# A change to a kernel

A Trainium2 kernel in Tile for eight cores. Each change is traced through the code before it is run; then its result is given, and at the end why.

## The inputs

From the reference program:

~~~python
kernel_name = 'mk_macaron_d2_jaxref_r8_5f0de3'
~~~

The reference program's inputs, by name, type and shape, before any split over the cores:

~~~text
L0_attn_tokens: bfloat16 [4, 512, 128]
L0_attn_norm_w: bfloat16 [128]
L0_attn_Wq: bfloat16 [128, 1024]
L0_attn_Wkv: bfloat16 [128, 2048]
L0_attn_Wout: bfloat16 [1024, 128]
L0_attn_Wg: bfloat16 [128, 16]
L0_ffn_W1: bfloat16 [512, 128]
L0_ffn_b1: bfloat16 [512]
L0_ffn_W2: bfloat16 [128, 512]
L0_ffn_b2: bfloat16 [128]
L1_attn_ln_gamma: bfloat16 [128]
L1_attn_ln_beta: bfloat16 [128]
L1_attn_w_qkv: bfloat16 [3072, 128]
L1_attn_w_out: bfloat16 [128, 1024]
L1_attn_b_out: bfloat16 [128]
L1_ffn_Wg: bfloat16 [128, 8]
L1_ffn_bg: bfloat16 [8]
L1_ffn_W1: bfloat16 [8, 128, 512]
L1_ffn_W2: bfloat16 [8, 512, 128]
L1_ffn_W3: bfloat16 [8, 128, 512]
~~~

## The kernel

This version passes the check below. Parts that the changes do not touch are left out, as marked.

~~~python
import concourse.bass as bass
from concourse import mybir
from concourse.libnrt import (
    PhysicalAddress,
    get_dma_mask_from_physical,
    logical_to_physical_core_id,
)
from concourse.kernels.custom_comms.operand import DstId, remote_transfer
F32 = mybir.dt.float32
F16 = mybir.dt.float16
I32 = mybir.dt.int32
BF16 = mybir.dt.bfloat16
ACT = mybir.ActivationFunctionType
OP = mybir.AluOpType
AX = mybir.AxisListType
BATCH = ("core_a", "core_b")
def input_shard_spec():
    return {
        "L0_attn_tokens": (BATCH, "hbm", None),
        "L0_attn_Wq": (None, "hbm"),
        "L0_attn_Wg": (None, "hbm"),
        "L0_attn_Wout": ("hbm", None),
        "L1_attn_w_out": (None, "hbm"),
    }
def _phys(arm, rank):
    lg = arm.logical % 128
    return logical_to_physical_core_id(
        lg - lg % 8 + rank, arm.node_id_4 & 1, trn_type="TRN2"
    )
def _bits(mask):
    return [e for e in range(16) if mask >> e & 1]
class K:
    def __init__(self, tc, ins, outs):
        self.tc, self.nc, self.ins, self.out = tc, tc.nc, ins, outs[0]
        self.bg, self.credit, self.need = [], 0.0, 0.0
    def tick(self, dt=None):
        self.credit = 0.0 if dt is None else self.credit + dt
        while self.bg and (dt is None or self.credit >= self.need):
            self.credit -= self.need
            try:
                self.need = next(self.bg[0]) or 0.0
            except StopIteration:
                self.bg.pop(0)
                self.need = 0.0
        if not self.bg:
            self.credit = self.need = 0.0
    def drain(self):
        self.tick()
    def pair_exchange(self, cc, sem, send, recv):
        tc = self.tc
        for arm in tc.SwitchCoreId([mybir.EngineType.Pool], n=256):
            me = arm.pa.phys
            rank = arm.logical % 8
            par = rank % 2
            taken = 0
            transfers = []
            for s in range(2):
                dst = _phys(arm, rank - par + s)
                free = _bits(get_dma_mask_from_physical(me, dst) & ~taken)[:8]
                assert len(free) == 8
                mask = sum(1 << e for e in free)
                taken |= mask
                pa = PhysicalAddress.from_phys(dst)
                transfers.append(
                    remote_transfer(
                        dst_ids=[DstId(rid=pa.rid, pnc=pa.pnc)],
                        dma_engine_mask=mask,
                        remote_sem=sem.sem,
                        src=send(s),
                        dst=recv[:, par, :],
                    )
                )
            cc.remote_dma_fused(transfers)
        cc.wait_inc(sem, 16, acquire=[recv[:]])
    def gather_to_zero(self, cc, sem, src, recv):
        tc = self.tc
        n = {}
# ... lines 78 to 94 left out
    def S(self, dt=F32):
        return self.pp.tile([128, 2, 512 if dt == F32 else 1024], dt, name="ps_S", tag="S", bufs=3)
    def o(self, dt=F32):
        return self.pp.tile([128, 512 if dt == F32 else 1024], dt, name="ps_o", tag="o", bufs=2)
    def t(self, shape, dt, name, j, bufs=1):
        return self.wk.tile(shape, dt, name=f"{name}{j}", bufs=bufs)
    def stats(self, x, c, j, act):
        nc = self.nc
        st = self.t([128, 6], F32, "ln_st", j)
        mv = self.t([128, 2], F32, "ln_mv", j)
        r = self.t([128, 1], F32, "ln_r", j)
        nc.vector.bn_stats(st[:], x[:])
        nc.vector.bn_aggr(mv[:], st[:])
        if act:
            nc.scalar.activation(r[:], mv[:, 1:2], ACT.Ln, bias=self.eps[c][:])
            nc.scalar.activation(r[:], r[:], ACT.Exp, scale=-0.5)
            return mv, r
        F, B = 0.703952253, 2.38924456
        al = (0.5 * F**3) ** 0.25
        v = self.t([128, 2], F32, "ln_v", j)
        y = self.t([128, 2], F32, "ln_y", j)
        a = self.t([128, 2], F32, "ln_a", j)
        nc.vector.tensor_scalar(v[:, 0:1], mv[:, 1:2], c, None, OP.add)
        nc.vector.tensor_scalar(v[:, 1:2], mv[:, 1:2], c, al, OP.add, OP.mult)
        nc.vector.tensor_scalar(
            y[:, 0:1].bitcast(I32), v[:, 0:1].bitcast(I32), -0.5, float(0x5F1FFFF9), OP.mult, OP.add
        )
        nc.vector.scalar_tensor_tensor(a[:, 0:1], y[:, 0:1], y[:, 0:1], v[:, 1:2], OP.mult, OP.mult)
        nc.vector.scalar_tensor_tensor(y[:, 1:2], a[:, 0:1], al * B, y[:, 0:1], OP.subtract, OP.mult)
        nc.vector.scalar_tensor_tensor(a[:, 1:2], y[:, 1:2], y[:, 1:2], v[:, 1:2], OP.mult, OP.mult)
        nc.vector.scalar_tensor_tensor(r[:], a[:, 1:2], al**3 * 3.0 / F**2, y[:, 1:2], OP.subtract, OP.mult)
        return mv, r
    def normed(self, x, c, j, act):
        mv, r = self.stats(x, c, j, act)
        xh = self.t([128, 128], F16, "xh", j)
        self.nc.vector.tensor_scalar(xh[:], x[:], mv[:, 0:1], r[:], OP.subtract, OP.mult)
        return xh, mv, r
    def xpose(self, xh):
        p = self.o(F16)
        self.nc.tensor.transpose(p[:, 0:128], xh[:], self.id16[:])
        return p
    def ffn(self, x, x_new, j, act):
        nc = self.nc
        xb = self.t([128, 128], F32, "ffn_xb", j)
        nc.gpsimd.tensor_tensor(xb[:], x[:], self.hb2[:], OP.add)
        xh, _, _ = self.normed(x, 1e-5, j, act)
        yield 1.7
        pt = self.xpose(xh)
        yield 0.4
        xT = self.t([128, 128], F16, "xT", j)
        nc.vector.tensor_copy(xT[:], pt[:, 0:128])
        p = self.o()
        for c in range(4):
            nc.tensor.matmul(
                p[:, c * 128 : (c + 1) * 128], self.b1p[:, c * 128 : (c + 1) * 128], self.e0[:],
                start=c == 0, stop=False, skip_group_check=True,
            )
        yield 0.4
        for c in range(4):
            nc.tensor.matmul(
                p[:, c * 128 : (c + 1) * 128], self.q1T[:, c * 128 : (c + 1) * 128], xT[:],
                start=False, stop=True, skip_group_check=True,
            )
        yield 0.5
        h = self.t([128, 4, 128], F16, "ffn_h", j)
        hf = h[:].rearrange("p c t -> p (c t)")
        nc.scalar.activation(hf[:, 0:256], p[:, 0:256], ACT.Relu)
        nc.vector.tensor_scalar(hf[:, 256:512], p[:, 256:512], 0.0, None, OP.max)
        yield 0.7
        y = self.o()
        for c in range(4):
            nc.tensor.matmul(y[:, 0:128], h[:, c, :], self.q2T[:, c, :], start=c == 0, stop=c == 3)
        yield 0.5
        nc.vector.tensor_tensor(x_new[:], y[:, 0:128], xb[:], OP.add)
        yield 0.1
    def attn_in(self, cc, sem, x, c, gamma, beta, post, xnT, j, act):
        nc = self.nc
        xh, _, _ = self.normed(x, c, j, act)
        yield 1.7
        pt = self.xpose(xh)
        yield 0.4
        mine = self.t([128, 128], F16, "xmine", j)
        nc.vector.tensor_scalar(
            mine[:], pt[:, 0:128], gamma, post if beta is None else beta, OP.mult, OP.mult if beta is None else OP.add
        )
        self.pair_exchange(cc, sem, lambda s: mine[:], xnT)
        yield
    def proj(self, A, w):
        nc = self.nc
        xw = A.xnT[w][:].rearrange("p r t -> p (r t)")
        for t in range(2):
            p = self.S()
            for i in range(2):
                c = 2 * t + i
                nc.tensor.matmul(p[:, i, 0:256], A.wq(c), xw, start=True, stop=True)
                nc.tensor.matmul(p[:, i, 256:512], A.wk(c), xw, start=True, stop=True)
            for i in range(2):
                c = 2 * t + i
                eng = nc.scalar.copy if i == 0 else nc.vector.tensor_copy
                eng(A.qk[c][:, :, w * 256 : w * 256 + 256], p[:, i, :].rearrange("p (s q) -> p s q", s=2))
            yield
        p = self.S()
        for i in range(2):
            nc.tensor.matmul(p[:, i, :], A.xnT[w][:, i, :], A.wv, start=True, stop=True)
        for i in range(2):
            eng = nc.scalar.copy if i == 0 else nc.vector.tensor_copy
            eng(self.v[:, 2 * i + w, :, 0:64], p[:, i, :].rearrange("p (h e) -> p h e", h=8))
        if A.wg is not None:
            p = self.o()
            for i in range(2):
                nc.tensor.matmul(
                    p[:, i * 8 : (i + 1) * 8], A.xnT[w][:, i, :], A.wg, start=True, stop=True
                )
            nc.scalar.activation(A.eg[w][:].rearrange("p a b -> p (a b)"), p[:, 0:16], ACT.Exp, scale=-1.0)
            nc.vector.tensor_scalar(A.eg[w][:], A.eg[w][:], 1.0, None, OP.add)
        yield
    C0 = 2.0**-23 * 1e-5 / (1.0 + 2.0**-23)
    ORDER = [0, 2, 1, 3]
    def attn(self, A):
        nc, wk = self.nc, self.wk
        POS = {t: i for i, t in enumerate(self.ORDER)}
# ... lines 216 to 219 left out
        N = len(slots)
# ... lines 221 to 224 left out
        def at(i):
            return slots[i] if 0 <= i < N else None
        def width(sl):
            return sum(len(ks) for _, _, ks, _ in sl[2]) * 128
        for s in range(N + 6):
            s1, s2 = at(s), at(s - 2)
            if s1:
                _, c, segs = s1
                q, k = A.qk[c][:, 0, :], A.qk[c][:, 1, :]
                P1 = self.S()
                for g, (qt, base, ks, dg) in enumerate(segs):
                    for hb, r in ((0, lo), (1, hi)):
                        rhs = k[r, 0 : len(ks) * 128]
# ... lines 238 to 243 left out
                for g, (qt, base, ks, dg) in enumerate(segs):
                    d = base + dg * 128
                    for hb, r, h0 in halves:
                        nc.tensor.matmul(
                            P1[:, hb, d + h0 * 64 : d + h0 * 64 + 64], self.mB2[r, h0, :], self.idb[r, r],
                            start=False, stop=True, skip_group_check=True,
                        )
                for g, (qt, base, ks, dg) in enumerate(segs):
                    nc.vector.tensor_reduce(m[:, s, g, :], P1[:, :, base : base + len(ks) * 128], AX.X, OP.max)
            if s2:
                _, c, segs = s2
                q, k = A.qk[c][:, 0, :], A.qk[c][:, 1, :]
                P2 = self.S()
                first = True
                for qt, base, ks, dg in segs:
                    for i, kt in enumerate(ks):
                        for hb, r in ((0, lo), (1, hi)):
                            nc.tensor.matmul(
# ... lines 262 to 274 left out
                for g, (qt, base, ks, dg) in enumerate(segs):
                    for hb in range(2):
                        nc.tensor.matmul(
                            P2[:, hb, base : base + len(ks) * 128].rearrange("p (b t) -> p b t", t=128),
                            m[:, s - 2, g, hb : hb + 1].to_broadcast([128, 128]),
                            self.negid[:].unsqueeze(1).to_broadcast([128, len(ks), 128]),
                            start=False, stop=True, skip_group_check=True,
                        )
                n = width(s2)
                P = self.t([128, 2, 512], BF16, "P", 0, bufs=5)
                nc.scalar.activation(P[:, :, 0:n], P2[:, :, 0:n], ACT.Exp, scale=0.125)
                Pt[s - 2] = P
            s3 = at(s - 3)
            if s3 and (s3[0] == 0 or s3[2][0][0] == 3):
                w, c, _ = s3
                group = [s - 3] if w == 0 else [s - 4, s - 3]
                o = self.o()
                ov = o[:, 0:260].rearrange("p (q h e) -> p q h e", q=2, h=2)
                qi = 0
                for g in group:
                    P = Pt.pop(g)
# ... lines 296 to 326 left out
            if s5 and s5[1] == 3 and (s5[0] == 0 or s5[2][0][0] == 3):
                w = s5[0]
                po = self.o()
                for i in range(2):
                    for c in range(4):
                        nc.tensor.matmul(
                            po[:, i * 128 : (i + 1) * 128], oT[w][:, c, i, :], A.wo[:, c, :],
                            start=c == 0, stop=c == 3,
                        )
                nc.vector.tensor_copy(A.part[w][:].rearrange("p r d -> p (r d)"), po[:, 0:256])
                self.pair_exchange(A.cc, A.sems[w], lambda i, w=w: A.part[w][:, i, :], A.recv[w])
                if w == 0:
                    self.bg.append(A.after(0))
            yield s
    def join(self, A, xa, xo, w):
        nc = self.nc
        yield 2.2
        t = self.t([128, 128], F32, "jn", w)
        nc.vector.tensor_tensor(t[:], xa[:], A.recv[w][:, 0, :], OP.add)
        nc.vector.tensor_tensor(xo[:], t[:], A.recv[w][:, 1, :], OP.add)
        yield
    def moe_head(self, x, M, j, act):
        nc = self.nc
        xh, mv, r = self.normed(x, 1e-5, j, act)
        X = self.t([128, 128], F32, "moeX", j)
        nc.gpsimd.tensor_scalar(X[:], x[:], mv[:, 0:1], r[:], OP.subtract, OP.mult)
        nc.gpsimd.tensor_scalar(X[:], X[:], 0.5, None, OP.mult)
        M.base = self.t([128, 128], F32, "moe_base", j)
        nc.gpsimd.tensor_tensor(M.base[:], X[:], x[:], OP.add)
        yield 1.7
        pt = self.xpose(xh)
        yield 0.4
        xT = self.t([128, 128], F16, "xT", j)
        nc.vector.tensor_copy(xT[:], pt[:, 0:128])
        yield 0.4
        lg = self.o()
        nc.tensor.matmul(lg[:, 0:8], self.e0[:], self.bgp[:], start=True, stop=False)
        nc.tensor.matmul(lg[:, 0:8], xT[:], self.mwg[:], start=False, stop=True)
        yield 0.4
        srt = self.t([128, 8], F32, "srt", j)
        idx = self.t([128, 8], mybir.dt.uint32, "idx", j)
        dl = self.t([128, 1], F32, "dl", j)
        th = self.t([128, 1], F32, "th", j)
        nc.vector.max(srt[:], lg[:, 0:8])
        nc.vector.tensor_tensor(dl[:], srt[:, 1:2], srt[:, 0:1], OP.subtract)
        if act:
            nc.scalar.activation(th[:], dl[:], ACT.Exp)
        else:
            nc.scalar.activation(th[:], dl[:], ACT.Tanh, scale=0.5)
        nc.vector.max_index(idx[:], srt[:], lg[:, 0:8])
# ... lines 377 to 380 left out
        )
        yield 0.9
        w12 = self.t([128, 2], F32, "w12", j)
        G = self.t([128, 8], F32, "moeG", j)
        W = self.t([128, 8], F16, "moeW", j)
        if act:
            nc.vector.tensor_scalar(w12[:, 0:1], th[:], 1.0, None, OP.add)
            nc.vector.scalar_tensor_tensor(G[:], eq[:, 1, :], th[:], eq[:, 0, :], OP.mult, OP.add)
            nc.vector.reciprocal(w12[:, 1:2], w12[:, 0:1])
            nc.vector.tensor_scalar(W[:], G[:], w12[:, 1:2], None, OP.mult)
        else:
            nc.vector.tensor_scalar(w12[:, 0:1], th[:], -0.5, 0.5, OP.mult, OP.add)
            nc.vector.tensor_scalar(w12[:, 1:2], th[:], 0.5, 0.5, OP.mult, OP.add)
# ... lines 394 to 396 left out
        M.xs = self.t([128, 8, 128], F16, "xs", j)
# ... lines 398 to 409 left out
    def moe_loop(self, M, x_new, j, last_silu=None):
        nc = self.nc
        y = None
        hs = {}
        for e in range(10):
            if e < 8:
                p = self.S()
                for i, wt in enumerate((self.mw1, self.mw3)):
                    for c in range(4):
                        nc.tensor.matmul(
                            p[:, i, c * 128 : (c + 1) * 128], wt[:, e, c::4], M.xs[:, e, :], start=True, stop=True
                        )
                sl = self.t([128, 512], BF16, "moe_s", 0, bufs=2)
                nc.scalar.activation(sl[:], p[:, 0, :], ACT.Silu)
                h = self.t([128, 4, 128], BF16, "moe_h", 0, bufs=3)
                nc.vector.tensor_tensor(h[:].rearrange("p c t -> p (c t)"), p[:, 1, :], sl[:], OP.mult)
                hs[e] = h
                if e == 7 and last_silu:
                    last_silu()
            if e >= 2:
                if y is None:
                    y = self.o()
                h = hs.pop(e - 2)
                for c in range(4):
                    nc.tensor.matmul(
                        y[:, 0:128], h[:, c, :], self.mw2[:, e - 2, c, :], start=(e == 2 and c == 0),
                        stop=(e == 9 and c == 3),
                    )
            yield
        nc.vector.scalar_tensor_tensor(x_new[:], y[:, 0:128], 0.5, M.base[:], OP.mult, OP.add)
        yield
    def quantize(self, w, s, tag):
        nc, wk = self.nc, self.wk
        p = self.S()[:, 0, :]
        nc.tensor.matmul(p[:, 0:1], self.ones32[:], s[:], start=True, stop=True)
        thr = wk.tile([128, 2], F32, name="qt" + tag)
        nc.vector.tensor_scalar(thr[:, 0:1], p[:, 0:1], 0.5 / 65536.0, 0.5e-5, OP.mult, OP.add)
        nc.vector.tensor_scalar(thr[:, 1:2], p[:, 0:1], -0.5 / 65536.0, -0.5e-5, OP.mult, OP.add)
        neg = wk.tile([128, 512], BF16, name="qn" + tag)
        nc.vector.tensor_scalar(neg[:], w[:], thr[:, 1:2], None, OP.is_lt)
        q = wk.tile([128, 512], BF16, name="qq" + tag)
        nc.vector.scalar_tensor_tensor(q[:], w[:], thr[:, 0:1], neg[:], OP.is_gt, OP.subtract)
        return q
    def transpose4(self, dst, src, scale=None, eng="s"):
        nc = self.nc
        p = self.S(BF16)
        for c in range(4):
            nc.tensor.transpose(p[:, 0, c * 128 : (c + 1) * 128], src[:, c * 128 : (c + 1) * 128], self.idb[:])
        if eng == "s":
            nc.scalar.mul(dst, p[:, 0, 0:512], 1.0 if scale is None else scale)
        else:
            nc.vector.tensor_scalar(dst, p[:, 0, 0:512], 1.0 if scale is None else scale, None, OP.mult)
    def run(self):
        tc, nc, ins = self.tc, self.nc, self.ins
        from contextlib import ExitStack
        from types import SimpleNamespace as NS
        E = mybir.EngineType
        with ExitStack() as st:
            self.cp = cp = st.enter_context(tc.tile_pool(name="const", bufs=1))
            self.wk = st.enter_context(tc.tile_pool(name="work", bufs=1))
            self.pp = st.enter_context(tc.psum_pool(name="psum", bufs=1))
            def load(eng, shape, src, name):
                t = cp.tile(shape, BF16, name=name)
                eng.dma_start(t[:], src)
                return t
            w1 = cp.tile([128, 512], BF16, name="w1")
# ... lines 476 to 478 left out
            xin = cp.tile([128, 2, 128], BF16, name="xin")
            nc.sync.dma_start(xin[:], ins["L0_attn_tokens"][0, :, :].rearrange("(j p) d -> p j d", j=2))
            w2 = load(nc.sync, [128, 512], ins["L0_ffn_W2"][:, :], "w2")
            b2b = load(nc.sync, [128, 128], ins["L0_ffn_b2"][:].unsqueeze(0).to_broadcast([128, 128]), "b2b")
            self.b1p = cp.tile([128, 512], BF16, name="b1p")
            nc.gpsimd.memset(self.b1p[:], 0.0)
            nc.scalar.dma_start(self.b1p[0:1, :], ins["L0_ffn_b1"][:].unsqueeze(0))
            def col(name):
                t = load(nc.scalar, [128, 1], ins[name][:].unsqueeze(1), name + "_b")
                f = cp.tile([128, 1], F32, name=name + "_f")
                return t, f
            cols = [col(n) for n in ("L0_attn_norm_w", "L1_attn_ln_gamma", "L1_attn_ln_beta")]
            normw, gamma, beta = (f for _, f in cols)
            pid = nc.sync.partition_id()
            off = (pid % 2) * 512
            wq0 = load(nc.sync, [128, 512], ins["L0_attn_Wq"][:, :], "wq0")
            wk0 = load(nc.sync, [128, 512], ins["L0_attn_Wkv"][:, bass.ds(off, 512)], "wk0")
            wv0 = load(nc.sync, [128, 512], ins["L0_attn_Wkv"][:, bass.ds(off + 1024, 512)], "wv0")
            wg0 = load(nc.scalar, [128, 8], ins["L0_attn_Wg"][:, :], "wg0")
            wo0 = load(nc.scalar, [128, 4, 128], ins["L0_attn_Wout"][:, :].rearrange("(c p) d -> p c d", p=128), "wo0")
            self.mwg = load(nc.scalar, [128, 8], ins["L1_ffn_Wg"][:, :], "mwg")
            self.bgp = cp.tile([128, 8], BF16, name="bgp")
            nc.gpsimd.memset(self.bgp[:], 0.0)
            nc.scalar.dma_start(self.bgp[0:1, :], ins["L1_ffn_bg"][:].unsqueeze(0))
            bob = load(nc.scalar, [128, 128], ins["L1_attn_b_out"][:].unsqueeze(0).to_broadcast([128, 128]), "bob")
            wqkv1 = cp.tile([128, 3, 512], BF16, name="wqkv1")
            for s in range(3):
                nc.sync.dma_start(
                    wqkv1[:, s, :].rearrange("p (c d) -> p c d", c=4),
                    ins["L1_attn_w_qkv"][bass.ds(off + s * 1024, 512), :].rearrange("(c p) d -> p c d", p=128),
                )
            wo1 = load(nc.sync, [128, 512], ins["L1_attn_w_out"][:, :], "wo1")
            self.mw1 = cp.tile([128, 8, 512], BF16, name="mw1")
            self.mw3 = cp.tile([128, 8, 512], BF16, name="mw3")
            self.mw2 = cp.tile([128, 8, 4, 128], BF16, name="mw2")
            def bulk(g):
                e = slice(g * 2, g * 2 + 2)
                for t in (self.mw1, self.mw3):
                    nc.gpsimd.memset(t[:, g * 2, 0:2], 0.0)
                nc.gpsimd.memset(self.mw2[:, g * 2, 0, 0:2], 0.0)
                nc.sync.dma_start(self.mw1[:, e, :], ins["L1_ffn_W1"][e, :, :].rearrange("e d h -> d e h"))
                nc.sync.dma_start(self.mw3[:, e, :], ins["L1_ffn_W3"][e, :, :].rearrange("e d h -> d e h"))
                nc.sync.dma_start(
                    self.mw2[:, e, :, :], ins["L1_ffn_W2"][e, :, :].rearrange("e (p c) d -> p e c d", c=4)
                )
            self.ones32 = cp.tile([128, 128], F32, name="ones32")
            nc.vector.memset(self.ones32[:], 1.0)
            id32 = cp.tile([128, 128], F32, name="id32")
# ... lines 527 to 530 left out
            self.id16 = cp.tile([128, 128], F16, name="id16")
            self.idb = cp.tile([128, 128], BF16, name="idb")
            self.negid = cp.tile([128, 128], BF16, name="negid")
# ... lines 534 to 536 left out
            for c in (1e-5, self.C0):
                self.eps[c] = cp.tile([128, 1], F32, name=f"eps{len(self.eps)}")
                nc.vector.memset(self.eps[c][:], c)
            self.e0 = cp.tile([128, 128], BF16, name="e0")
            nc.gpsimd.memset(self.e0[:], 0.0)
            nc.gpsimd.memset(self.e0[0:1, :], 1.0)
            self.hb2 = cp.tile([128, 128], F32, name="hb2")
# ... lines 544 to 547 left out
            self.maskA = cp.tile([128, 128], BF16, name="maskA")
# ... lines 549 to 553 left out
            self.maskB = cp.tile([128, 128], BF16, name="maskB")
# ... lines 555 to 559 left out
            self.mA2 = cp.tile([128, 2, 128], BF16, name="mA2")
            self.mB2 = cp.tile([128, 2, 128], BF16, name="mB2")
            for dst, src in ((self.mA2, self.maskA), (self.mB2, self.maskB)):
                for p in range(2):
                    for h in range(2):
                        nc.scalar.dma_start(dst[p * 64 : p * 64 + 64, h, :], src[h * 64 : h * 64 + 64, :])
            self.v = cp.tile([128, 4, 8, 65], F16, name="v")
            nc.gpsimd.memset(self.v[:, :, :, 64:65], 1.0)
            f16x = lambda n: [cp.tile([128, 2, 128], F16, name=f"{n}_{w}") for w in range(2)]
            f32x = lambda n: [cp.tile([128, 2, 128], F32, name=f"{n}_{w}") for w in range(2)]
# ... lines 570 to 572 left out
            recvF = [cp.tile([128, 8, 128], BF16, name=f"recvF{w}") for w in range(2)]
# ... lines 574 to 583 left out
            def pair(n):
                return [cp.tile([128, 128], F32, name=f"x{n}_{w}") for w in range(2)]
            def weave(*gens):
                gens = list(gens)
                while gens:
                    for g in list(gens):
                        try:
                            next(g)
                        except StopIteration:
                            gens.remove(g)
            def seq(*gens):
                for g in gens:
                    yield from g
            st.enter_context(tc.manual_schedule(engines={E.PE, E.DVE, E.Activation}))
            nc.scalar.preload_act_table_set("natural_log_exp_and_others")
            x0, x1, x2, x3, x4, x4b, x5 = (pair(n) for n in ("0", "1", "2", "3", "4", "4b", "5"))
            for w in range(2):
                nc.vector.tensor_copy(x0[w][:], xin[:, w, :])
            qs = [self.wk.tile([128, 1], F32, name=f"qs{i}") for i in range(2)]
            for i, w in enumerate((w1, w2)):
                nc.vector.tensor_reduce(qs[i][:], w[:], AX.X, OP.add, apply_absolute_value=True)
            q1 = self.quantize(w1, qs[0], "1")
            self.q1T = cp.tile([128, 512], BF16, name="q1T")
            self.transpose4(self.q1T[:], q1)
            ffn0 = [self.ffn(x0[w], x1[w], w, True) for w in range(2)]
            for _ in range(2):
                for g in ffn0:
                    next(g)
            q2 = self.quantize(w2, qs[1], "2")
            self.q2T = cp.tile([128, 4, 128], BF16, name="q2T")
            for _ in range(1):
                for g in ffn0:
                    next(g)
            self.transpose4(self.q2T[:].rearrange("p c d -> p (c d)"), q2, 0.5)
            A0 = NS(
                xnT=xnT[0], wq=lambda c: wq0[:, c * 128 : (c + 1) * 128], wk=lambda c: wk0[:, c * 128 : (c + 1) * 128],
                wv=wv0[:], wo=wo0, wg=wg0[:], part=part[0], recv=recv[0], cc=cc, sems=sems[2:4],
                qk=[self.t([128, 2, 512], F16, "qk", c) for c in range(4)],
                eg=[self.t([128, 2, 8], F32, "eg", w) for w in range(2)],
            )
            g0 = [
                seq(ffn0[w], self.attn_in(cc, sems[w], x1[w], self.C0, normw[:], None, (1.0 + 2.0**-23) ** -0.5, xnT[0][w], w, True))
                for w in range(2)
            ]
            weave(*g0)
            self.iota8 = cp.tile([128, 8], F32, name="iota8")
            for e in range(8):
                nc.gpsimd.memset(self.iota8[:, e : e + 1], float(e))
            bo = cp.tile([128, 128], F32, name="bo")
            nc.gpsimd.tensor_copy(bo[:], bob[:])
            for g in range(4):
                bulk(g)
            wT = cp.tile([128, 3, 512], BF16, name="wT")
            wo1T = cp.tile([128, 4, 128], BF16, name="wo1T")
            for s in range(3):
                self.transpose4(wT[:, s, :], wqkv1[:, s, :], eng="sv"[s % 2])
            self.transpose4(wo1T[:].rearrange("p c d -> p (c d)"), wo1, eng="v")
            M = [[NS(), NS()], [NS(), NS()]]
            A0.after = lambda w: seq(
                self.join(A0, x1[w], x2[w], w), self.ffn(x2[w], x3[w], w, w == 0), self.moe_head(x3[w], M[0][w], w, w == 0)
            )
            xo = [cp.tile([128, 128], BF16, name=f"x6_{w}") for w in range(2)]
            A1 = NS(**vars(A0))
            A1.xnT, A1.part, A1.recv, A1.sems, A1.wg = xnT[1], part[1], recv[1], sems[6:8], None
            A1.wq = lambda c: wT[:, 0, c * 128 : (c + 1) * 128]
            A1.wk = lambda c: wT[:, 1, c * 128 : (c + 1) * 128]
            A1.wv, A1.wo = wT[:, 2, :], wo1T
            A1.after = lambda w: seq(self.join(A1, x4b[w], x5[w], w), self.moe_head(x5[w], M[1][w], w, w == 0))
            def layer(A, Ms, xn):
                g = self.attn(A)
                for s in g:
                    self.tick(1.2)
                    if s >= 12:
                        break
                def rest():
                    for _ in g:
                        yield 0.8
                    yield from A.after(1)
                r = rest()
                while self.bg:
                    next(r)
                    self.tick(1.0)
                self.bg.append(r)
                nc.scalar.preload_act_table_set("silu_and_others")
                for _ in self.moe_loop(Ms[0], xn[0], 0):
                    self.tick(0.9)
                self.drain()
            weave(self.proj(A0, 0))
            weave(self.proj(A0, 1))
            layer(A0, M[0], x4)
            def in1(w):
                yield from self.attn_in(cc, sems[4 + w], x4[w], 1e-5, gamma[:], beta[:], None, xnT[1][w], w, w == 1)
                nc.gpsimd.tensor_tensor(x4b[w][:], x4[w][:], bo[:], OP.add)
            self.bg.append(in1(0))
            for _ in self.moe_loop(
                M[0][1], x4[1], 1, lambda: nc.scalar.preload_act_table_set("natural_log_exp_and_others")
            ):
                self.tick(0.9)
            self.drain()
            weave(in1(1), self.proj(A1, 0))
            weave(self.proj(A1, 1))
            layer(A1, M[1], xo)
            def final(w):
                self.gather_to_zero(cc, sems[8 + w], xo[w][:], recvF[w])
                nc.sync.dma_start(
                    self.out[:, :, :].flatten().rearrange("(r j p f) -> j p r f", r=8, j=2, p=128)[w], recvF[w][:]
                )
# ... lines 691 to 693 left out
            final(1)
def kernel(tc, ins, outs):
    K(tc, ins, outs).run()
~~~

## The check

Each version is built for the chip and then run in the instruction-level simulator with its race detector on. The run must end, and the outputs must be finite and agree with the reference within bounds. A version can fail by a data race, a semaphore race, a deadlock, NaN or inf, wrong values, a read of memory that it has not written, or a refusal by the build. The simulator fills memory that was never written with NaN and refuses most reads of bytes that still belong to an earlier tile. Tile gives a tile its slot at its first write; tiles of one tag take their slots in the order in which the code first writes them, while other ready work may be reordered; a deadlock over slots is found when the kernel is built.

## Change 1, to the kernel above

~~~diff
--- before.py
+++ after.py
@@ -1,3 +1,4 @@
+from types import SimpleNamespace as NS
 import concourse.bass as bass
 from concourse import mybir
 from concourse.libnrt import (
@@ -98,51 +99,51 @@
         return self.pp.tile([128, 512 if dt == F32 else 1024], dt, name="ps_o", tag="o", bufs=2)
     def t(self, shape, dt, name, j, bufs=1):
         return self.wk.tile(shape, dt, name=f"{name}{j}", bufs=bufs)
-    def stats(self, x, c, j, act):
+    def normed(self, x, c, j, act, R):
         nc = self.nc
         st = self.t([128, 6], F32, "ln_st", j)
-        mv = self.t([128, 2], F32, "ln_mv", j)
-        r = self.t([128, 1], F32, "ln_r", j)
-        nc.vector.bn_stats(st[:], x[:])
+        R.mv = mv = self.t([128, 2], F32, "ln_mv", j)
+        R.r = r = self.t([128, 1], F32, "ln_r", j)
+        nc.vector.bn_stats(st[:], x)
         nc.vector.bn_aggr(mv[:], st[:])
         if act:
             nc.scalar.activation(r[:], mv[:, 1:2], ACT.Ln, bias=self.eps[c][:])
             nc.scalar.activation(r[:], r[:], ACT.Exp, scale=-0.5)
-            return mv, r
-        F, B = 0.703952253, 2.38924456
-        al = (0.5 * F**3) ** 0.25
-        v = self.t([128, 2], F32, "ln_v", j)
-        y = self.t([128, 2], F32, "ln_y", j)
-        a = self.t([128, 2], F32, "ln_a", j)
-        nc.vector.tensor_scalar(v[:, 0:1], mv[:, 1:2], c, None, OP.add)
-        nc.vector.tensor_scalar(v[:, 1:2], mv[:, 1:2], c, al, OP.add, OP.mult)
-        nc.vector.tensor_scalar(
-            y[:, 0:1].bitcast(I32), v[:, 0:1].bitcast(I32), -0.5, float(0x5F1FFFF9), OP.mult, OP.add
-        )
-        nc.vector.scalar_tensor_tensor(a[:, 0:1], y[:, 0:1], y[:, 0:1], v[:, 1:2], OP.mult, OP.mult)
-        nc.vector.scalar_tensor_tensor(y[:, 1:2], a[:, 0:1], al * B, y[:, 0:1], OP.subtract, OP.mult)
-        nc.vector.scalar_tensor_tensor(a[:, 1:2], y[:, 1:2], y[:, 1:2], v[:, 1:2], OP.mult, OP.mult)
-        nc.vector.scalar_tensor_tensor(r[:], a[:, 1:2], al**3 * 3.0 / F**2, y[:, 1:2], OP.subtract, OP.mult)
-        return mv, r
-    def normed(self, x, c, j, act):
-        mv, r = self.stats(x, c, j, act)
-        xh = self.t([128, 128], F16, "xh", j)
-        self.nc.vector.tensor_scalar(xh[:], x[:], mv[:, 0:1], r[:], OP.subtract, OP.mult)
-        return xh, mv, r
+            yield 0.9
+        else:
+            F, B = 0.703952253, 2.38924456
+            al = (0.5 * F**3) ** 0.25
+            v = self.t([128, 2], F32, "ln_v", j)
+            y = self.t([128, 2], F32, "ln_y", j)
+            a = self.t([128, 2], F32, "ln_a", j)
+            g = nc.gpsimd
+            g.tensor_scalar(v[:, 0:1], mv[:, 1:2], c, None, OP.add)
+            g.tensor_scalar(v[:, 1:2], mv[:, 1:2], c, al, OP.add, OP.mult)
+            g.tensor_scalar(
+                y[:, 0:1].bitcast(I32), v[:, 0:1].bitcast(I32), -0.5, float(0x5F1FFFF9), OP.mult, OP.add
+            )
+            g.scalar_tensor_tensor(a[:, 0:1], y[:, 0:1], y[:, 0:1], v[:, 1:2], OP.mult, OP.mult)
+            g.scalar_tensor_tensor(y[:, 1:2], a[:, 0:1], al * B, y[:, 0:1], OP.subtract, OP.mult)
+            g.scalar_tensor_tensor(a[:, 1:2], y[:, 1:2], y[:, 1:2], v[:, 1:2], OP.mult, OP.mult)
+            g.scalar_tensor_tensor(r[:], a[:, 1:2], al**3 * 3.0 / F**2, y[:, 1:2], OP.subtract, OP.mult)
+            yield 2.0
+        R.xh = self.t([128, 128], F16, "xh", j)
+        nc.vector.tensor_scalar(R.xh[:], x, mv[:, 0:1], r[:], OP.subtract, OP.mult)
+        yield 0.3
     def xpose(self, xh):
         p = self.o(F16)
         self.nc.tensor.transpose(p[:, 0:128], xh[:], self.id16[:])
         return p
-    def ffn(self, x, x_new, j, act):
+    def ffn(self, x, x_new, j, act, eng="s"):
         nc = self.nc
         xb = self.t([128, 128], F32, "ffn_xb", j)
-        nc.gpsimd.tensor_tensor(xb[:], x[:], self.hb2[:], OP.add)
-        xh, _, _ = self.normed(x, 1e-5, j, act)
-        yield 1.7
-        pt = self.xpose(xh)
+        nc.gpsimd.tensor_tensor(xb[:], x, self.hb2[:], OP.add)
+        R = NS()
+        yield from self.normed(x, 1e-5, j, act, R)
+        pt = self.xpose(R.xh)
         yield 0.4
         xT = self.t([128, 128], F16, "xT", j)
-        nc.vector.tensor_copy(xT[:], pt[:, 0:128])
+        (nc.scalar.copy if eng == "s" else nc.vector.tensor_copy)(xT[:], pt[:, 0:128])
         p = self.o()
         for c in range(4):
             nc.tensor.matmul(
@@ -158,8 +159,10 @@
         yield 0.5
         h = self.t([128, 4, 128], F16, "ffn_h", j)
         hf = h[:].rearrange("p c t -> p (c t)")
-        nc.scalar.activation(hf[:, 0:256], p[:, 0:256], ACT.Relu)
-        nc.vector.tensor_scalar(hf[:, 256:512], p[:, 256:512], 0.0, None, OP.max)
+        if eng == "s":
+            nc.scalar.activation(hf, p[:], ACT.Relu)
+        else:
+            nc.vector.tensor_scalar(hf, p[:], 0.0, None, OP.max)
         yield 0.7
         y = self.o()
         for c in range(4):
@@ -169,9 +172,9 @@
         yield 0.1
     def attn_in(self, cc, sem, x, c, gamma, beta, post, xnT, j, act):
         nc = self.nc
-        xh, _, _ = self.normed(x, c, j, act)
-        yield 1.7
-        pt = self.xpose(xh)
+        R = NS()
+        yield from self.normed(x[:], c, j, act, R)
+        pt = self.xpose(R.xh)
         yield 0.4
         mine = self.t([128, 128], F16, "xmine", j)
         nc.vector.tensor_scalar(
@@ -188,17 +191,17 @@
                 c = 2 * t + i
                 nc.tensor.matmul(p[:, i, 0:256], A.wq(c), xw, start=True, stop=True)
                 nc.tensor.matmul(p[:, i, 256:512], A.wk(c), xw, start=True, stop=True)
-            for i in range(2):
-                c = 2 * t + i
-                eng = nc.scalar.copy if i == 0 else nc.vector.tensor_copy
-                eng(A.qk[c][:, :, w * 256 : w * 256 + 256], p[:, i, :].rearrange("p (s q) -> p s q", s=2))
+            eng = nc.scalar.copy if t == 0 else nc.vector.tensor_copy
+            eng(
+                A.qk[:, 2 * t : 2 * t + 2, :, w * 256 : w * 256 + 256],
+                p[:].rearrange("p i (s q) -> p i s q", s=2),
+            )
             yield
         p = self.S()
         for i in range(2):
             nc.tensor.matmul(p[:, i, :], A.xnT[w][:, i, :], A.wv, start=True, stop=True)
-        for i in range(2):
-            eng = nc.scalar.copy if i == 0 else nc.vector.tensor_copy
-            eng(self.v[:, 2 * i + w, :, 0:64], p[:, i, :].rearrange("p (h e) -> p h e", h=8))
+        eng = nc.scalar.copy if w == 0 else nc.vector.tensor_copy
+        eng(self.v[:, w:4:2, :, 0:64], p[:].rearrange("p i (h e) -> p i h e", h=8))
         if A.wg is not None:
             p = self.o()
             for i in range(2):
@@ -230,7 +233,7 @@
             s1, s2 = at(s), at(s - 2)
             if s1:
                 _, c, segs = s1
-                q, k = A.qk[c][:, 0, :], A.qk[c][:, 1, :]
+                q, k = A.qk[:, c, 0, :], A.qk[:, c, 1, :]
                 P1 = self.S()
                 for g, (qt, base, ks, dg) in enumerate(segs):
                     for hb, r in ((0, lo), (1, hi)):
@@ -252,7 +255,7 @@
                     nc.vector.tensor_reduce(m[:, s, g, :], P1[:, :, base : base + len(ks) * 128], AX.X, OP.max)
             if s2:
                 _, c, segs = s2
-                q, k = A.qk[c][:, 0, :], A.qk[c][:, 1, :]
+                q, k = A.qk[:, c, 0, :], A.qk[:, c, 1, :]
                 P2 = self.S()
                 first = True
                 for qt, base, ks, dg in segs:
@@ -284,6 +287,7 @@
                 P = self.t([128, 2, 512], BF16, "P", 0, bufs=5)
                 nc.scalar.activation(P[:, :, 0:n], P2[:, :, 0:n], ACT.Exp, scale=0.125)
                 Pt[s - 2] = P
+            yield s
             s3 = at(s - 3)
             if s3 and (s3[0] == 0 or s3[2][0][0] == 3):
                 w, c, _ = s3
@@ -333,7 +337,7 @@
                             po[:, i * 128 : (i + 1) * 128], oT[w][:, c, i, :], A.wo[:, c, :],
                             start=c == 0, stop=c == 3,
                         )
-                nc.vector.tensor_copy(A.part[w][:].rearrange("p r d -> p (r d)"), po[:, 0:256])
+                nc.scalar.copy(A.part[w][:].rearrange("p r d -> p (r d)"), po[:, 0:256])
                 self.pair_exchange(A.cc, A.sems[w], lambda i, w=w: A.part[w][:, i, :], A.recv[w])
                 if w == 0:
                     self.bg.append(A.after(0))
@@ -345,19 +349,20 @@
         nc.vector.tensor_tensor(t[:], xa[:], A.recv[w][:, 0, :], OP.add)
         nc.vector.tensor_tensor(xo[:], t[:], A.recv[w][:, 1, :], OP.add)
         yield
-    def moe_head(self, x, M, j, act):
+    def moe_head(self, x, M, j, act, eng="s"):
         nc = self.nc
-        xh, mv, r = self.normed(x, 1e-5, j, act)
+        R = NS()
+        yield from self.normed(x[:], 1e-5, j, act, R)
+        xh, mv, r = R.xh, R.mv, R.r
         X = self.t([128, 128], F32, "moeX", j)
         nc.gpsimd.tensor_scalar(X[:], x[:], mv[:, 0:1], r[:], OP.subtract, OP.mult)
         nc.gpsimd.tensor_scalar(X[:], X[:], 0.5, None, OP.mult)
         M.base = self.t([128, 128], F32, "moe_base", j)
         nc.gpsimd.tensor_tensor(M.base[:], X[:], x[:], OP.add)
-        yield 1.7
         pt = self.xpose(xh)
         yield 0.4
         xT = self.t([128, 128], F16, "xT", j)
-        nc.vector.tensor_copy(xT[:], pt[:, 0:128])
+        (nc.scalar.copy if eng == "s" else nc.vector.tensor_copy)(xT[:], pt[:, 0:128])
         yield 0.4
         lg = self.o()
         nc.tensor.matmul(lg[:, 0:8], self.e0[:], self.bgp[:], start=True, stop=False)
@@ -426,6 +431,7 @@
                 hs[e] = h
                 if e == 7 and last_silu:
                     last_silu()
+                yield
             if e >= 2:
                 if y is None:
                     y = self.o()
@@ -462,7 +468,6 @@
     def run(self):
         tc, nc, ins = self.tc, self.nc, self.ins
         from contextlib import ExitStack
-        from types import SimpleNamespace as NS
         E = mybir.EngineType
         with ExitStack() as st:
             self.cp = cp = st.enter_context(tc.tile_pool(name="const", bufs=1))
@@ -482,9 +487,9 @@
             b2b = load(nc.sync, [128, 128], ins["L0_ffn_b2"][:].unsqueeze(0).to_broadcast([128, 128]), "b2b")
             self.b1p = cp.tile([128, 512], BF16, name="b1p")
             nc.gpsimd.memset(self.b1p[:], 0.0)
-            nc.scalar.dma_start(self.b1p[0:1, :], ins["L0_ffn_b1"][:].unsqueeze(0))
+            nc.sync.dma_start(self.b1p[0:1, :], ins["L0_ffn_b1"][:].unsqueeze(0))
             def col(name):
-                t = load(nc.scalar, [128, 1], ins[name][:].unsqueeze(1), name + "_b")
+                t = load(nc.sync, [128, 1], ins[name][:].unsqueeze(1), name + "_b")
                 f = cp.tile([128, 1], F32, name=name + "_f")
                 return t, f
             cols = [col(n) for n in ("L0_attn_norm_w", "L1_attn_ln_gamma", "L1_attn_ln_beta")]
@@ -494,13 +499,13 @@
             wq0 = load(nc.sync, [128, 512], ins["L0_attn_Wq"][:, :], "wq0")
             wk0 = load(nc.sync, [128, 512], ins["L0_attn_Wkv"][:, bass.ds(off, 512)], "wk0")
             wv0 = load(nc.sync, [128, 512], ins["L0_attn_Wkv"][:, bass.ds(off + 1024, 512)], "wv0")
-            wg0 = load(nc.scalar, [128, 8], ins["L0_attn_Wg"][:, :], "wg0")
-            wo0 = load(nc.scalar, [128, 4, 128], ins["L0_attn_Wout"][:, :].rearrange("(c p) d -> p c d", p=128), "wo0")
-            self.mwg = load(nc.scalar, [128, 8], ins["L1_ffn_Wg"][:, :], "mwg")
+            wg0 = load(nc.sync, [128, 8], ins["L0_attn_Wg"][:, :], "wg0")
+            wo0 = load(nc.sync, [128, 4, 128], ins["L0_attn_Wout"][:, :].rearrange("(c p) d -> p c d", p=128), "wo0")
+            self.mwg = load(nc.sync, [128, 8], ins["L1_ffn_Wg"][:, :], "mwg")
             self.bgp = cp.tile([128, 8], BF16, name="bgp")
             nc.gpsimd.memset(self.bgp[:], 0.0)
-            nc.scalar.dma_start(self.bgp[0:1, :], ins["L1_ffn_bg"][:].unsqueeze(0))
-            bob = load(nc.scalar, [128, 128], ins["L1_attn_b_out"][:].unsqueeze(0).to_broadcast([128, 128]), "bob")
+            nc.sync.dma_start(self.bgp[0:1, :], ins["L1_ffn_bg"][:].unsqueeze(0))
+            bob = load(nc.sync, [128, 128], ins["L1_attn_b_out"][:].unsqueeze(0).to_broadcast([128, 128]), "bob")
             wqkv1 = cp.tile([128, 3, 512], BF16, name="wqkv1")
             for s in range(3):
                 nc.sync.dma_start(
@@ -514,8 +519,8 @@
             def bulk(g):
                 e = slice(g * 2, g * 2 + 2)
                 for t in (self.mw1, self.mw3):
-                    nc.gpsimd.memset(t[:, g * 2, 0:2], 0.0)
-                nc.gpsimd.memset(self.mw2[:, g * 2, 0, 0:2], 0.0)
+                    nc.gpsimd.tensor_copy(t[:, g * 2, 0:1], x1[1][:, 0:1])
+                nc.gpsimd.tensor_copy(self.mw2[:, g * 2, 0, 0:1], x1[1][:, 0:1])
                 nc.sync.dma_start(self.mw1[:, e, :], ins["L1_ffn_W1"][e, :, :].rearrange("e d h -> d e h"))
                 nc.sync.dma_start(self.mw3[:, e, :], ins["L1_ffn_W3"][e, :, :].rearrange("e d h -> d e h"))
                 nc.sync.dma_start(
@@ -562,7 +567,7 @@
             for dst, src in ((self.mA2, self.maskA), (self.mB2, self.maskB)):
                 for p in range(2):
                     for h in range(2):
-                        nc.scalar.dma_start(dst[p * 64 : p * 64 + 64, h, :], src[h * 64 : h * 64 + 64, :])
+                        nc.sync.dma_start(dst[p * 64 : p * 64 + 64, h, :], src[h * 64 : h * 64 + 64, :])
             self.v = cp.tile([128, 4, 8, 65], F16, name="v")
             nc.gpsimd.memset(self.v[:, :, :, 64:65], 1.0)
             f16x = lambda n: [cp.tile([128, 2, 128], F16, name=f"{n}_{w}") for w in range(2)]
@@ -596,29 +601,31 @@
                     yield from g
             st.enter_context(tc.manual_schedule(engines={E.PE, E.DVE, E.Activation}))
             nc.scalar.preload_act_table_set("natural_log_exp_and_others")
-            x0, x1, x2, x3, x4, x4b, x5 = (pair(n) for n in ("0", "1", "2", "3", "4", "4b", "5"))
-            for w in range(2):
-                nc.vector.tensor_copy(x0[w][:], xin[:, w, :])
+            x1, x2, x3, x4, x4b, x5 = (pair(n) for n in ("1", "2", "3", "4", "4b", "5"))
             qs = [self.wk.tile([128, 1], F32, name=f"qs{i}") for i in range(2)]
-            for i, w in enumerate((w1, w2)):
-                nc.vector.tensor_reduce(qs[i][:], w[:], AX.X, OP.add, apply_absolute_value=True)
-            q1 = self.quantize(w1, qs[0], "1")
-            self.q1T = cp.tile([128, 512], BF16, name="q1T")
-            self.transpose4(self.q1T[:], q1)
-            ffn0 = [self.ffn(x0[w], x1[w], w, True) for w in range(2)]
+            ffn0 = [self.ffn(xin[:, w, :], x1[w], w, True, "sv"[w]) for w in range(2)]
             for _ in range(2):
                 for g in ffn0:
                     next(g)
+                if _ == 0:
+                    nc.vector.tensor_reduce(qs[0][:], w1[:], AX.X, OP.add, apply_absolute_value=True)
+            nc.vector.tensor_reduce(qs[1][:], w2[:], AX.X, OP.add, apply_absolute_value=True)
+            q1 = self.quantize(w1, qs[0], "1")
+            self.q1T = cp.tile([128, 512], BF16, name="q1T")
+            for g in ffn0:
+                next(g)
+            self.transpose4(self.q1T[:], q1)
+            for g in ffn0:
+                next(g)
             q2 = self.quantize(w2, qs[1], "2")
             self.q2T = cp.tile([128, 4, 128], BF16, name="q2T")
-            for _ in range(1):
-                for g in ffn0:
-                    next(g)
+            for g in ffn0:
+                next(g)
             self.transpose4(self.q2T[:].rearrange("p c d -> p (c d)"), q2, 0.5)
             A0 = NS(
                 xnT=xnT[0], wq=lambda c: wq0[:, c * 128 : (c + 1) * 128], wk=lambda c: wk0[:, c * 128 : (c + 1) * 128],
                 wv=wv0[:], wo=wo0, wg=wg0[:], part=part[0], recv=recv[0], cc=cc, sems=sems[2:4],
-                qk=[self.t([128, 2, 512], F16, "qk", c) for c in range(4)],
+                qk=self.t([128, 4, 2, 512], F16, "qk", 0),
                 eg=[self.t([128, 2, 8], F32, "eg", w) for w in range(2)],
             )
             g0 = [
@@ -635,12 +642,14 @@
                 bulk(g)
             wT = cp.tile([128, 3, 512], BF16, name="wT")
             wo1T = cp.tile([128, 4, 128], BF16, name="wo1T")
-            for s in range(3):
-                self.transpose4(wT[:, s, :], wqkv1[:, s, :], eng="sv"[s % 2])
-            self.transpose4(wo1T[:].rearrange("p c d -> p (c d)"), wo1, eng="v")
+            def prep():
+                for s in range(3):
+                    self.transpose4(wT[:, s, :], wqkv1[:, s, :])
+                    yield
+                self.transpose4(wo1T[:].rearrange("p c d -> p (c d)"), wo1)
             M = [[NS(), NS()], [NS(), NS()]]
             A0.after = lambda w: seq(
-                self.join(A0, x1[w], x2[w], w), self.ffn(x2[w], x3[w], w, w == 0), self.moe_head(x3[w], M[0][w], w, w == 0)
+                self.join(A0, x1[w], x2[w], w), self.ffn(x2[w][:], x3[w], w, False), self.moe_head(x3[w], M[0][w], w, False)
             )
             xo = [cp.tile([128, 128], BF16, name=f"x6_{w}") for w in range(2)]
             A1 = NS(**vars(A0))
@@ -648,29 +657,37 @@
             A1.wq = lambda c: wT[:, 0, c * 128 : (c + 1) * 128]
             A1.wk = lambda c: wT[:, 1, c * 128 : (c + 1) * 128]
             A1.wv, A1.wo = wT[:, 2, :], wo1T
-            A1.after = lambda w: seq(self.join(A1, x4b[w], x5[w], w), self.moe_head(x5[w], M[1][w], w, w == 0))
-            def layer(A, Ms, xn):
+            A1.after = lambda w: seq(self.join(A1, x4b[w], x5[w], w), self.moe_head(x5[w], M[1][w], w, False))
+            def layer(A, Ms, xn, tail=None):
                 g = self.attn(A)
+                n = 0
                 for s in g:
-                    self.tick(1.2)
-                    if s >= 12:
+                    self.tick(0.6)
+                    n += s == 12
+                    if n == 2:
                         break
                 def rest():
                     for _ in g:
-                        yield 0.8
+                        yield 0.4
                     yield from A.after(1)
                 r = rest()
                 while self.bg:
                     next(r)
-                    self.tick(1.0)
+                    self.tick(0.5)
                 self.bg.append(r)
                 nc.scalar.preload_act_table_set("silu_and_others")
                 for _ in self.moe_loop(Ms[0], xn[0], 0):
-                    self.tick(0.9)
+                    self.tick(0.45)
+                if tail:
+                    while self.bg:
+                        self.tick(0.5)
+                        next(tail, None)
+                    for _ in tail:
+                        pass
                 self.drain()
             weave(self.proj(A0, 0))
             weave(self.proj(A0, 1))
-            layer(A0, M[0], x4)
+            layer(A0, M[0], x4, prep())
             def in1(w):
                 yield from self.attn_in(cc, sems[4 + w], x4[w], 1e-5, gamma[:], beta[:], None, xnT[1][w], w, w == 1)
                 nc.gpsimd.tensor_tensor(x4b[w][:], x4[w][:], bo[:], OP.add)
@@ -678,7 +695,7 @@
             for _ in self.moe_loop(
                 M[0][1], x4[1], 1, lambda: nc.scalar.preload_act_table_set("natural_log_exp_and_others")
             ):
-                self.tick(0.9)
+                self.tick(0.45)
             self.drain()
             weave(in1(1), self.proj(A1, 0))
             weave(self.proj(A1, 1))
~~~

### Trace

1. Hunks in order.
- `NS` becomes a module import.
- `stats` folds into the generator `normed(x, c, j, act, R)`, and its `act=False` branch moves to `nc.gpsimd`. Tiles are `ln_*`, `xh`.
- `ffn` takes an AP and an `eng` that picks ScalarE or VectorE for the `xT` copy and the ReLU.
- `attn_in` and `moe_head` use the new `normed`.
- `proj` evacuates both banks of an `S` tile in one copy. `qk` becomes one `[128, 4, 2, 512]` F16 tile.
- `attn` gains a mid-step `yield s`, and `part` is copied by ScalarE.
- `moe_loop` gains a yield for `e < 8`.
- Small loads move from the scalar to the sync queue.
- `bulk` replaces memsets by `tensor_copy` from `x1[1]`.
- `x0` is removed, and the start order of `ffn0` changes.
- The layer-1 weight transposes become `prep()`, run as `tail` of `layer`; ticks are halved.

2. Is every `ffn0` step preceded by its data? With `act=True` the yields of `ffn` are: 1 after Ln/Exp, 2 after `xh`, 3 after `xpose`, 4 after the `b1p` matmuls, 5 after the `q1T` matmuls, 6 after ReLU, 7 after the `q2T` matmuls. The first loop makes two calls and reaches yield 2. `quantize(w1...)` follows; the next call transposes; `self.transpose4(self.q1T[:], q1)` is written; then the `b1p` step runs; q2 is quantized; then the `q1T` step reads an already written `q1T`. `transpose4` of `q2T` precedes `weave(*g0)`, in which yields 6 and 7 occur. `qs[0]` is reduced at `_ == 0`, and `qs[1]` before `quantize(w2...)`. Each producer is traced before its reader.

3. Do the two `o` slots suffice there? After yield 3, `pt0` and `pt1` hold both. In step 4 generator 0 copies `pt0` to `xT0` on ScalarE, and its `p`, from `self.o()`, takes at its first write a slot that one of the copies has freed; generator 1 does likewise. ReLU reads `p0` before `y0` is first written, and the same holds for 1. `quantize` and `transpose4` use tag `S`, so neither competes for these slots.

4. Types after `x0` disappears. `xin[:, w, :]` is BF16 `[128,128]`. It enters `bn_stats` (F32 output), GpSimd `tensor_tensor` with F32 `hb2`, and `tensor_scalar` with F32 pointer scalars `mv`, `r`. VectorE computes in FP32, so the statistics are those of the upcast copy. Callers agree with the signature: `x2[w][:]` to `ffn`, `x[:]` inside `attn_in` and `moe_head`; `moe_head` keeps the tile for its own `x[:]`.

5. New GpSimd chain: seven instructions over `v`, `y`, `a`, `r`, all SBUF, all `[128, 1]` columns. The Trainium skill's GPSIMD page bars PSUM, which does not occur here. A core owns the same 16 partitions for every operand, so its warning on cores reading each other's output is not met, and Tile adds the waits in any case. `tensor_scalar` with two operations already runs on GpSimd in `moe_head`. Does `scalar_tensor_tensor` exist there, and does the I32 bitcast keep FP32 arithmetic? The same page says the ordinary elementwise path computes in fp32, with exact integer addition only for an all-integer `TENSOR_TENSOR`. The seed is thus about 1.596e9 minus half the bits, inside int32. The Trainium skill does not say whether `scalar_tensor_tensor` is accepted on GpSimd; this stays open as a risk of refusal.

6. Who writes the `ln_v0`-type tiles for w = 0, now always non-`act` in `after(0)`? The branch itself writes `v[:, 0:1]`, `v[:, 1:2]`, `y[:, 0:1]`, `a[:, 0:1]`, `y[:, 1:2]`, `a[:, 1:2]`, each before use. `R.mv` and `R.r` are read by `moe_head` right after `normed` ends, and `j` chains are sequential, so no other `ln_mv{j}` intervenes.

7. `moe_head` with `act=False` uses `ACT.Tanh` at scale 0.5 for w = 0 as well, with weights 0.5 − 0.5·th and 0.5 + 0.5·th, the sigmoid identity already used for w = 1. It may run while the log/exp set is active. The ScalarE page warns that a missing function gives wrong results without a fault, but adds that a compiler pass places a load before every activation that needs one. A cost at most.

8. `proj` shapes. Trip t = 0, w = 0: output `A.qk[:, 0:2, :, 0:256]` is (128, 2, 2, 256); input `p[:]` (128, 2, 512) becomes (128, 2, 2, 256). For t = 1, w = 1: `[:, 2:4, :, 256:512]`, same counts. `c = 2t + i` matches index i. For `v`, `w:4:2` gives w and w + 2, equal to `2*i + w`; output (128, 2, 8, 64). Reads over two banks of an `S` tile already occur in the `P2` Exp. Readers use `A.qk[:, c, 0, :]`, as written. A1 copies A0's `qk`; layer 0 ends with `drain`, so its readers are traced first.

9. The mid-step yield in `attn`: can a background step now starve `o`? The s1 and s2 parts allocate only `S` and `P`, and consume each `P1`, `P2` before the yield. The set of `o` tiles held at the new yield therefore equals that held at the previous end yield. The background runs only `self.bg[0]`, and the printed stages of `ffn` hold one `o` at a time. Lines 296 to 326 are left out. The printed lines show no new overlap.

10. `layer` break: s = 12 now comes twice and `n == 2` breaks at the second, the same point as before. In `while self.bg`, `next(r)` could end early. Ten half steps remain if N = 12 (slot construction is left out), followed by all of `A.after(1)`, about twenty yields in layer 0. The background sum rises by about 1.2, so `r` should outlast it. If `after(1)` overlaps `after(0)`, each holds one `o` and uses `j`-separate tiles.

11. `moe_loop` new yield: at e = 2, `h0`, `h1`, `h2` fill three slots, and the e − 2 matmuls follow before `h3` is written. `y` is allocated after the yield, in the same loop trip. `hs.pop` order is unchanged.

12. `prep` as tail: three yields plus a last transpose. `next(tail, None)` tolerates the end, and `for _ in tail: pass` completes it, so `wo1T` is always written. First readers of `wT` are in `self.proj(A1, 0)`, after `layer(A0, ...)` returns. `transpose4` frees its `S` tile in its own call.

13. `bulk`: `x1[1]` is written by `weave(*g0)` before the calls, and the local name `x1` is bound earlier in `run`. The DMAs overwrite the marker column, tracked as WAW by Tile. Sync-queue loads wait only on early GpSimd memsets and mask writes (partly left out); none of the printed ones waits on a later sync DMA, so no cycle shows.

14. Exchange waits: each `pair_exchange` still sends before its `wait_inc`, with the same semaphore per call and increment 16. GpSimd's new arithmetic may sit behind a wait, but the awaited write is sent by a peer that issues its send first. `A.part` from ScalarE is written before the send reads it.

15. Weighing: orders, shapes and slots hold in the printed lines. The riskiest new access is `g.scalar_tensor_tensor` on GpSimd, together with the int32 bitcast. SBUF-only operands and the fp32 elementwise path support it without proving its acceptance. A refusal by the build ranks first among possible failures, a slot cycle inside unseen `attn` lines second. The forecast is a pass.

Verdict before the run: it passes the check (chance of passing: 66 in 100).

### Result

The version was refused by the build.

~~~text
ValueError: I-1617: Engine Pool is invalid for TensorScalarPtr instruction. Must be DVE. A scalar_tensor_tensor runs only on the Vector engine (DVE), and the compiler refuses the program. Use nc.vector.scalar_tensor_tensor
~~~

## Trying a fix

Steps 5 and 15 named this risk. Error I-1617 rejects Engine Pool for the four `g.scalar_tensor_tensor` lines in `normed`, since `g = nc.gpsimd`. Their second tensors are `[128, 1]` columns, so `tensor_scalar` with pointer scalars repeats the arithmetic and leaves the chain on GpSimd.

~~~diff
--- before.py
+++ after.py
@@ -123,8 +123,8 @@
                 y[:, 0:1].bitcast(I32), v[:, 0:1].bitcast(I32), -0.5, float(0x5F1FFFF9), OP.mult, OP.add
             )
-            g.scalar_tensor_tensor(a[:, 0:1], y[:, 0:1], y[:, 0:1], v[:, 1:2], OP.mult, OP.mult)
-            g.scalar_tensor_tensor(y[:, 1:2], a[:, 0:1], al * B, y[:, 0:1], OP.subtract, OP.mult)
-            g.scalar_tensor_tensor(a[:, 1:2], y[:, 1:2], y[:, 1:2], v[:, 1:2], OP.mult, OP.mult)
-            g.scalar_tensor_tensor(r[:], a[:, 1:2], al**3 * 3.0 / F**2, y[:, 1:2], OP.subtract, OP.mult)
+            g.tensor_scalar(a[:, 0:1], y[:, 0:1], y[:, 0:1], v[:, 1:2], OP.mult, OP.mult)
+            g.tensor_scalar(y[:, 1:2], a[:, 0:1], al * B, y[:, 0:1], OP.subtract, OP.mult)
+            g.tensor_scalar(a[:, 1:2], y[:, 1:2], y[:, 1:2], v[:, 1:2], OP.mult, OP.mult)
+            g.tensor_scalar(r[:], a[:, 1:2], al**3 * 3.0 / F**2, y[:, 1:2], OP.subtract, OP.mult)
             yield 2.0
         R.xh = self.t([128, 128], F16, "xh", j)
~~~

No `scalar_tensor_tensor` remains on GpSimd. `moe_head` already gives GpSimd a `tensor_scalar` with two pointer scalars, and operand order, F32 types and tile sizes stay the same. Two lines newly mix an immediate with a pointer on that engine. The int32 seed and the slot order in the left-out attention lines could still hide a second fault; a pass is more likely. Chance of passing: 77 in 100.

The patched version passed the check.

The run confirms that Pool accepts all four replacements, the two that mix an immediate with a pointer included, and that the outputs stay within bounds; the patched version was not run on a chip. The patch cures the fault and gives up nothing: the chain stays on GpSimd with the same operations and count. The int32 seed and the slot order in the attention lines, feared in the forecast, hid no second fault that the check finds.

## Why change 1 failed

An instruction must be one that its engine accepts, wherever its operands lie. The rule comes from the build's message: a `scalar_tensor_tensor` belongs to the Vector engine. Before the change the same four operations stood in `stats` as `nc.vector.scalar_tensor_tensor`, and that engine protected them.

The trace in hindsight. Step 5 met the place and asked the right question: "Does `scalar_tensor_tensor` exist there". It left that open as a risk of refusal, and step 15 then counted "SBUF-only operands and the fp32 elementwise path" as support for the very instruction. Neither bears on whether an engine takes an opcode. The printed code gave a warning: in the lines shown, `scalar_tensor_tensor` was called before the change only through `nc.vector`, in `stats`, `quantize`, `moe_head` and `moe_loop`, whereas two-operation `tensor_scalar` is called on GpSimd in `moe_head`. So only the latter had a precedent on Pool. Since one such instruction suffices for a refusal on every build, the doubt deserved more weight than a 66 chance of passing.

Step 7's Tanh on the non-`act` path for both values of w stands in the patched version, which passed; whether it costs a table load was not shown. Step 14 let GpSimd arithmetic sit behind the `wait_inc`; by default `cc.wait_inc` only declares the coming count and holds no engine, and later uses of the acquired `recv` wait for it. Step 2 listed seven yields of `ffn` and missed the eighth, after `x_new` is written; its order of producers and readers is unaffected. Step 3 said that generator 1 does likewise, but with `"sv"[w]` it copies `pt1` to `xT1` on VectorE, not on ScalarE; that the two `o` slots suffice still holds. Step 13 said that sync-queue loads wait only on early GpSimd memsets and mask writes; the loads in `bulk` also wait for the marker copies, which read `x1[1]`, and the passing run shows no deadlock from it.

To carry over. When a change moves instructions from VectorE to GpSimd, check each opcode separately for acceptance on Pool: `scalar_tensor_tensor` is refused there, while a `tensor_scalar` with `[128, 1]` pointer scalars can express the same arithmetic on single columns.
